# A change to a kernel

A Trainium2 kernel in Tile for eight cores. Each change is traced through the code before it is run; then its result is given, and at the end why.

## The reference

~~~python
import numpy as np
import jax
import jax.numpy as jnp
def _softmax(x, axis=-1):
    return jax.nn.softmax(x, axis=axis)
def _gelu(x):
    return jax.nn.gelu(x, approximate=True)
def _silu(x):
    return jax.nn.silu(x)
def _sigmoid(x):
    return jax.nn.sigmoid(x)
def _layernorm(x, axis=-1, eps=1e-5):
    m = jnp.mean(x, axis=axis, keepdims=True)
    v = jnp.var(x, axis=axis, keepdims=True)
    return (x - m) / jnp.sqrt(v + eps)
def _scatter_add(tgt, idx, src, axis=0):
    return tgt.at[idx].add(src)
def _segment_sum(src, seg, n):
    return jax.ops.segment_sum(src, seg, n)
kernel_name = 'mk_conv_preact_d2_conv_nchw512_fcde54'
def setup_float32(seed: int = 0):
    np.random.seed(seed)
    _w = jnp.asarray
    def _rec_inputs():
        import jax
        import jax.numpy as jnp
        _gk = jax.random.key(0)
        x = -0.0002928 + 1 * jax.random.normal(jax.random.fold_in(_gk, 1), (8, 512, 32, 32), jnp.float32)
        return x
    x = _rec_inputs()
    def _L0_conv_setup():
        import jax, jax.numpy as jnp
        import numpy as np
        N_GROUPS = 32
        N_HEADS = 8
        GN_EPS = 1e-05
        key = jax.random.key(0)
        k1, k2, k3 = jax.random.split(key, 3)
        B, C, H, W = (8, 512, 32, 32)
        x = jax.random.normal(k1, (B, C, H, W), dtype=jnp.float32)
        gn_w = jnp.ones((C,), dtype=jnp.float32)
        gn_b = jnp.zeros((C,), dtype=jnp.float32)
        qkv_w = jax.random.normal(k2, (3 * C, C), dtype=jnp.float32) * 0.02
        qkv_b = jnp.zeros((3 * C,), dtype=jnp.float32)
        proj_w = jax.random.normal(k3, (C, C), dtype=jnp.float32) * 0.02
        proj_b = jnp.zeros((C,), dtype=jnp.float32)
        return {'x': x, 'gn_w': gn_w, 'gn_b': gn_b, 'qkv_w': qkv_w, 'qkv_b': qkv_b, 'proj_w': proj_w, 'proj_b': proj_b}
    _L0_conv_all = _L0_conv_setup()
    _L0_conv_in = {k: v for k, v in _L0_conv_all.items() if k in ('gn_w', 'gn_b', 'qkv_w', 'qkv_b', 'proj_w', 'proj_b', )}
    del _L0_conv_all
    def _L1_conv_setup():
        import jax, jax.numpy as jnp
        import numpy as np
        B, C, H, W = (4, 512, 32, 32)
        HEADS = 8
        EPS = 1e-05
        key = jax.random.key(0)
        ks = jax.random.split(key, 9)
        s = 1.0 / np.sqrt(C)
        return {'x': jax.random.normal(ks[0], (B, C, H, W), dtype=jnp.float32), 'w_q': jax.random.normal(ks[1], (C, C), dtype=jnp.float32) * s, 'w_k': jax.random.normal(ks[2], (C, C), dtype=jnp.float32) * s, 'w_v': jax.random.normal(ks[3], (C, C), dtype=jnp.float32) * s, 'w_head': jax.random.normal(ks[4], (HEADS, HEADS), dtype=jnp.float32) * (1.0 / np.sqrt(HEADS)), 'in_gamma': jnp.ones((HEADS,), dtype=jnp.float32) + 0.1 * jax.random.normal(ks[5], (HEADS,), dtype=jnp.float32), 'in_beta': 0.1 * jax.random.normal(ks[6], (HEADS,), dtype=jnp.float32), 'w_proj': jax.random.normal(ks[7], (C, C), dtype=jnp.float32) * s, 'b_proj': 0.02 * jax.random.normal(ks[8], (C,), dtype=jnp.float32)}
    _L1_conv_all = _L1_conv_setup()
    _L1_conv_in = {k: v for k, v in _L1_conv_all.items() if k in ('w_q', 'w_k', 'w_v', 'w_head', 'in_gamma', 'in_beta', 'w_proj', 'b_proj', )}
    del _L1_conv_all
    return {
        "x": x,
        "L0_conv_gn_w": _L0_conv_in["gn_w"],
        "L0_conv_gn_b": _L0_conv_in["gn_b"],
        "L0_conv_qkv_w": _L0_conv_in["qkv_w"],
        "L0_conv_qkv_b": _L0_conv_in["qkv_b"],
        "L0_conv_proj_w": _L0_conv_in["proj_w"],
        "L0_conv_proj_b": _L0_conv_in["proj_b"],
        "L1_conv_w_q": _L1_conv_in["w_q"],
        "L1_conv_w_k": _L1_conv_in["w_k"],
        "L1_conv_w_v": _L1_conv_in["w_v"],
        "L1_conv_w_head": _L1_conv_in["w_head"],
        "L1_conv_in_gamma": _L1_conv_in["in_gamma"],
        "L1_conv_in_beta": _L1_conv_in["in_beta"],
        "L1_conv_w_proj": _L1_conv_in["w_proj"],
        "L1_conv_b_proj": _L1_conv_in["b_proj"],
    }
def reference_float32(x, L0_conv_gn_w, L0_conv_gn_b, L0_conv_qkv_w, L0_conv_qkv_b, L0_conv_proj_w, L0_conv_proj_b, L1_conv_w_q, L1_conv_w_k, L1_conv_w_v, L1_conv_w_head, L1_conv_in_gamma, L1_conv_in_beta, L1_conv_w_proj, L1_conv_b_proj):
    import jax
    import jax.numpy as jnp
    def _L0_conv_ref(x, gn_w, gn_b, qkv_w, qkv_b, proj_w, proj_b):
        import jax, jax.numpy as jnp
        import numpy as np
        N_GROUPS = 32
        N_HEADS = 8
        GN_EPS = 1e-05
        b, c, h, w = x.shape
        t = h * w
        xf = x.reshape(b, c, t)
        xg = xf.reshape(b, N_GROUPS, c // N_GROUPS * t)
        mean = jnp.mean(xg, axis=-1, keepdims=True)
        var = jnp.var(xg, axis=-1, keepdims=True)
        normed = ((xg - mean) * jax.lax.rsqrt(var + GN_EPS)).reshape(b, c, t)
        normed = normed * gn_w[None, :, None] + gn_b[None, :, None]
        qkv = jnp.einsum('oc,bct->bot', qkv_w, normed) + qkv_b[None, :, None]
        q, k, v = jnp.split(qkv, 3, axis=1)
        ch = c // N_HEADS
        scale = 1.0 / np.sqrt(np.sqrt(ch)).astype(np.float32)
        q = (q * scale).reshape(b * N_HEADS, ch, t)
        k = (k * scale).reshape(b * N_HEADS, ch, t)
        v = v.reshape(b * N_HEADS, ch, t)
        weight = jnp.einsum('bct,bcs->bts', q, k)
        weight = jax.nn.softmax(weight.astype(jnp.float32), axis=-1).astype(q.dtype)
        a = jnp.einsum('bts,bcs->bct', weight, v).reshape(b, c, t)
        out = jnp.einsum('oc,bct->bot', proj_w, xf + a) + proj_b[None, :, None]
        return out.reshape(b, -1, h, w)
    def _L1_conv_ref(x, w_q, w_k, w_v, w_head, in_gamma, in_beta, w_proj, b_proj):
        import jax, jax.numpy as jnp
        import numpy as np
        B, C, H, W = (4, 512, 32, 32)
        HEADS = 8
        EPS = 1e-05
        b, c, h, w = x.shape
        heads = w_head.shape[0]
        hd = c // heads
        t = h * w
        scale = hd ** (-0.5)
        xf = x.reshape(b, c, t)
        q = jnp.einsum('oc,bct->bot', w_q, xf).reshape(b, heads, hd, t)
        k = jnp.einsum('oc,bct->bot', w_k, xf).reshape(b, heads, hd, t)
        v = jnp.einsum('oc,bct->bot', w_v, xf).reshape(b, heads, hd, t)
        attn = jnp.einsum('bhdq,bhdT->bhqT', q, k) * scale
        attn = jnp.einsum('gh,bhqT->bgqT', w_head, attn)
        attn = jax.nn.softmax(attn, axis=-1)
        mean = jnp.mean(attn, axis=(-2, -1), keepdims=True)
        var = jnp.var(attn, axis=(-2, -1), keepdims=True)
        attn = (attn - mean) / jnp.sqrt(var + EPS)
        attn = attn * in_gamma[None, :, None, None] + in_beta[None, :, None, None]
        out = jnp.einsum('bhqT,bhdT->bhqd', attn, v)
        out = out.reshape(b, t, c)
        out = out @ w_proj.T + b_proj
        return out.transpose(0, 2, 1).reshape(b, c, h, w)
    def _gn(v, G=32, eps=1e-5):
        B_, C_, H_, W_ = v.shape
        g = v.reshape(B_, G, C_ // G, H_, W_)
        m = jnp.mean(g, axis=(2, 3, 4), keepdims=True)
        s = jnp.var(g, axis=(2, 3, 4), keepdims=True)
        return ((g - m) / jnp.sqrt(s + eps)).reshape(v.shape)
    def _ln_c(v, eps=1e-6):
        m = jnp.mean(v, axis=1, keepdims=True)
        s = jnp.var(v, axis=1, keepdims=True)
        return (v - m) / jnp.sqrt(s + eps)
    def _ln_t(v, eps=1e-5):
        m = jnp.mean(v, axis=-1, keepdims=True)
        s = jnp.var(v, axis=-1, keepdims=True)
        return (v - m) / jnp.sqrt(s + eps)
    def _to_tokens(v):
        B_, C_, H_, W_ = v.shape
        return v.reshape(B_, C_, H_ * W_).transpose(0, 2, 1)
    def _from_tokens(t, like):
        B_, C_, H_, W_ = like.shape
        return t.transpose(0, 2, 1).reshape(B_, C_, H_, W_)
    x = x + _L0_conv_ref(_gn(x), L0_conv_gn_w, L0_conv_gn_b, L0_conv_qkv_w, L0_conv_qkv_b, L0_conv_proj_w, L0_conv_proj_b)
    x = x + _L1_conv_ref(_gn(x), L1_conv_w_q, L1_conv_w_k, L1_conv_w_v, L1_conv_w_head, L1_conv_in_gamma, L1_conv_in_beta, L1_conv_w_proj, L1_conv_b_proj)
    return x
def setup_inputs():
    return {k: jnp.asarray(v).astype(jnp.bfloat16) for k, v in setup_float32(0).items()}
def reference(**inputs):
    out = reference_float32(**{k: v.astype(jnp.float32) for k, v in inputs.items()})
    return jax.tree.map(lambda v: v.astype(jnp.bfloat16), out)
~~~

## The kernel

This version passes the check below. Lines that stand in the diff are not repeated here, as marked.

~~~python
from concourse import bass, mybir
from concourse.libnrt import PhysicalAddress, get_dma_mask_from_physical, logical_to_physical_core_id
F32 = mybir.dt.float32
BF = mybir.dt.bfloat16
ACTF = mybir.ActivationFunctionType
ALU = mybir.AluOpType
AX = mybir.AxisListType
PE = mybir.EngineType.PE
POOL = mybir.EngineType.Pool
P = 128
C = 512
T = 1024
H = 8
D = 64
CT = C // P
TT = T // P
def input_shard_spec():
    return {"x": (("core_a", "core_b", "hbm"), None, None, None)}
def kernel(tc, ins, outs):
    nc = tc.nc
    out = outs[0]
    x_d = ins["x"].rearrange("b (ct p) h w -> p (b ct) (h w)", p=P)
    const = tc.sbuf_pool(name="const", bufs=1)
    keep = tc.sbuf_pool(name="keep", bufs=1)
    psum = tc.psum_pool(name="psum", bufs=2)
    dram = tc.tile_pool(name="dram", bufs=1, space=bass.MemoryType.DRAM)
    with const as const, keep as keep, psum as psum, dram as dram, tc.manual_schedule(engines={PE}):
        _body(tc, nc, ins, out, x_d, const, keep, psum, dram)
def _body(tc, nc, ins, out, x_d, const, keep, psum, dram):
    mm = nc.tensor.matmul
    dve = nc.vector
    act = nc.scalar
    pool = nc.gpsimd
    def big(name="big"):
        return psum.tile([P, 1024], F32, name=name, tag="big", bufs=3)
    def small(shape, dtype=F32, name="small"):
        return psum.tile(shape, dtype, name=name, tag="small", bufs=2)
    l0_cm = tc.sbuf_pool(name="l0", bufs=1)
# ... lines 39 to 67 stand in the diff
                       pattern=[[-16, 8], [0, 16]], channel_multiplier=1)
# ... lines 69 to 163 stand in the diff
    pool.memset(v1[:, :, :, D : D + 1], 1.0)
    def qk_piece(dst, off, hp, th):
        ps = small([P, 512], name="qk_ps")
        o = off + hp
        for ct in range(CT):
            mm(ps[:], qkvT[:, ct, o * P : o * P + P], xn[:, ct, th * 512 : th * 512 + 512],
               start=ct == 0, stop=ct == CT - 1)
        dve.tensor_scalar(out=dst[:, hp, th * 512 : th * 512 + 512], in0=ps[:], scalar1=qkvb[:, o : o + 1],
                          scalar2=None, op0=ALU.add)
    def v_piece(dst, xin, w, woff, tt, eng):
        ps = small([P, 512], name="v_ps")
        for ct in range(CT):
            mm(ps[:], xin[:, ct, tt * P : tt * P + P], w[:, ct, woff : woff + 512],
               start=ct == 0, stop=ct == CT - 1)
        o = dst[:, tt, :, 0:D]
        i = ps[:].rearrange("p (h d) -> p h d", d=D)
        if eng == 0:
# ... lines 181 to 195 stand in the diff
        ps = small([P, CT, P], BF, name="at_ps")
        for ct in range(CT):
            nc.tensor.transpose(ps[:, ct, :], a_nat[:, tb, ct * P : ct * P + P], ident[:])
        dve.tensor_tensor(out=y0[:, :, tb * P : tb * P + P], in0=ps[:], in1=x1[:, :, tb * P : tb * P + P], op=ALU.add)
    def proj0(ot, th):
        ps = small([P, 512], name="pj_ps")
        sl = slice(th * 512, th * 512 + 512)
        for ct in range(CT):
            mm(ps[:], pjT[:, ct, ot * P : ot * P + P], y0[:, ct, sl], start=ct == 0, stop=ct == CT - 1)
        dve.scalar_tensor_tensor(out=xp[:, ot, sl], in0=ps[:], scalar=pb0[:, ot : ot + 1], in1=x_sb[:, ot, sl],
# ... lines 206 to 227 stand in the diff
        h = 2 * hp + hh
# ... lines 229 to 349 stand in the diff
        for t in range(TT):
            mm(st["po"][:, g, 0 : D + 1], st["e"][:, t, g, :], v2[:, t, 4 * st["grp"] + g, :], start=t == 0, stop=t == TT - 1)
    def sq1(st):
        po = st["po"]
        for g in range(4):
            for t in range(TT):
                mm(po[:, g, D + 1 : D + 2], st["e2"][:, t, g, :], ones_b[:], start=t == 0, stop=t == TT - 1)
        gs = slice(4 * st["grp"], 4 * st["grp"] + 4)
        r = st["r"]
        rr = rall1[:, gs, r]
        dve.reciprocal(out=rr, in_=po[:, :, D])
        dve.tensor_tensor(out=o_nat[:, gs, r, :], in0=po[:, :, 0:D], in1=rr.unsqueeze(2).broadcast_to([P, 4, D]), op=ALU.mult)
# ... lines 362 to 374 stand in the diff
        t = keep.tile([P, 4, 8], F32, name=f"fst{grp}")
        dve.tensor_tensor(out=t[:], in0=rall1[:, gs, :], in1=rall1[:, gs, :], op=ALU.mult)
        dve.tensor_tensor(out=t[:], in0=t[:], in1=sqall[:, gs, :], op=ALU.mult)
        p2 = keep.tile([P, 4], F32, name=f"fp2{grp}")
        dve.tensor_reduce(out=p2[:], in_=t[:], axis=AX.X, op=ALU.add)
        ps = small([P, 4], name="fs_ps")
# ... lines 381 to 387 stand in the diff
        bias = keep.tile([P, CT, 4], F32, name=f"bias{grp}")
        dve.tensor_tensor(out=bias[:], in0=ysum[:, :, gs], in1=cf[:].unsqueeze(1).broadcast_to([P, CT, 4]), op=ALU.mult)
        dve.tensor_tensor(out=bias[:], in0=bias[:], in1=pb1[:].unsqueeze(2).broadcast_to([P, CT, 4]), op=ALU.add)
        xb = keep.tile([P, CT, 4, P], BF, name=f"xb{grp}", tag="w1T1")
        for ot in range(4):
            dve.tensor_tensor(out=xb[:, ot], in0=xp[:, ot, grp * 512 : grp * 512 + 512].rearrange("p (g t) -> p g t", g=4),
                              in1=bias[:, ot, :].unsqueeze(2).broadcast_to([P, 4, P]), op=ALU.add)
        fin[grp] = (al, xb)
    oT = keep.tile([P, CT, 4, P], BF, name="oT", tag="w1T0")
    def fin_tr(grp, g):
        ps = small([P, CT, P], BF, name="ot_ps")
        on = o_nat[:, 4 * grp + g].rearrange("p r d -> p (r d)")
        for ct in range(CT):
            nc.tensor.transpose(ps[:, ct, :], on[:, ct * P : ct * P + P], ident[:])
        copy_any(oT[:, :, g, :], ps[:])
    def fin_proj(grp, ot):
        al, xb = fin[grp]
        if grp not in yo:
            yo[grp] = keep.tile([P, CT, 4, P], BF, name=f"yo{grp}", tag="w1T2")
        ps = small([P, 4, P], name="fp_ps")
        for ct in range(CT):
            mm(ps[:].rearrange("p a b -> p (a b)"), wpT[:, ct, ot * P : ot * P + P],
               oT[:, ct].rearrange("p a b -> p (a b)"), start=ct == 0, stop=ct == CT - 1)
        for g in range(4):
# ... lines 412 to 420 stand in the diff
                rank = arm.logical % 8
                base = arm.logical - rank
                phys = [logical_to_physical_core_id(base + r, arm.node_id_4, trn_type="TRN2") for r in range(8)]
                pa = PhysicalAddress.from_phys(phys[0], node_id=arm.node_id_4)
                mask = get_dma_mask_from_physical(arm.pa.phys, phys[0])
                for k in range(2):
                    cc.remote_dma(recv[k][:, rank].rearrange("p a f -> p (a f)"),
                                  yo[grp][:, 2 * k : 2 * k + 2].rearrange("p a b c -> p (a b c)"),
                                  remote_sem=cc.sems[k], pid=pa.pnc, routing_id=pa.rid, dma_engine_mask=mask)
                if rank == 0:
                    for k in range(2):
                        total = sum(bin(get_dma_mask_from_physical(ph, phys[0])).count("1") for ph in phys)
                        cc.wait_inc(cc.sems[k], total, acquire=[recv[k][:]])
        for k in range(2):
            for j in range(2):
                eng = nc.sync if j % 2 else nc.scalar
                ot = 2 * k + j
                dst = out[:, ot * P : ot * P + P].rearrange("b p h w -> p b (h w)")[:, :, grp * 512 : grp * 512 + 512]
# ... lines 439 to 462 stand in the diff
    for g in range(4):
        av1(prev, g)
    sq1(prev)
    for g in range(4):
        fin_tr(1, g)
    fin_stats(1)
    for ot in range(4):
# ... lines 470 to 474 stand in the diff
~~~

## The check

Each version is built for the chip and then run in the instruction-level simulator with its race detector on. The run must end, and the outputs must be finite and agree with the reference within bounds. A version can fail by a data race, a semaphore race, a deadlock, NaN or inf, wrong values, a read of memory that it has not written, or a refusal by the build. The simulator fills memory that was never written with NaN and refuses most reads of bytes that still belong to an earlier tile. Tile gives a tile its slot at its first write; tiles of one tag take their slots in the order in which the code first writes them, while other ready work may be reordered; a deadlock over slots is found when the kernel is built.

## Change 1, to the kernel above

~~~diff
--- before.py
+++ after.py
@@ -39,29 +39,39 @@
     l0 = l0_cm.__enter__()
     x_sb = l0.tile([P, CT, T], BF, name="x_sb")
     for ct in range(CT):
-        nc.sync.dma_start(out=x_sb[:, ct, :], in_=x_d[:, ct, :])
-    def load_nat(pl, w, n, name, eng):
-        t = pl.tile([P, n, C], BF, name=name)
-        src = w.rearrange("(n p) c -> p n c", p=P)
-        for i in range(0, n, 4):
-            eng.dma_start(out=t[:, i : i + 4, :], in_=src[:, i : i + 4, :])
-        return t
-    def colvec(w, n, name):
-        raw = const.tile([P, n], BF, name=name + "_raw")
-        nc.gpsimd.dma_start(out=raw[:], in_=w.rearrange("(n p) -> p n", p=P))
-        t = const.tile([P, n], F32, name=name)
-        pool.tensor_copy(t[:], raw[:])
-        return t
-    def rowvec(w, n, name):
-        raw = const.tile([P, n], BF, name=name + "_raw")
-        nc.gpsimd.dma_start(out=raw[:], in_=w.rearrange("(o n) -> o n", o=1).broadcast_to([P, n]))
-        t = const.tile([P, n], F32, name=name)
-        pool.tensor_copy(t[:], raw[:])
-        return t
-    ident = const.tile([P, P], BF, name="ident")
-    pool.memset(ident[:], 0.0)
-    pool.affine_select(out=ident[:], in_=ident[:], compare_op=ALU.not_equal, fill=1.0, base=0,
-                       pattern=[[-1, P]], channel_multiplier=1)
+        eng = nc.scalar if ct % 2 else nc.sync
+        eng.dma_start(out=x_sb[:, ct, :], in_=x_d[:, ct, :])
+    qkvT = l0.tile([P, CT, 3 * C], BF, name="qkvT")
+    wq = ins["L0_conv_qkv_w"]
+    for o, n in ((0, 128), (512, 128), (1024, 512), (640, 384), (128, 384)):
+        nc.sync.dma_start_transpose(out=qkvT[:, :, o : o + n], in_=wq[o : o + n, :])
+    pjT = l0.tile([P, CT, C], BF, name="pjT")
+    nc.sync.dma_start_transpose(out=pjT[:], in_=ins["L0_conv_proj_w"][:, :])
+    w1T = []
+    for k in ("L1_conv_w_q", "L1_conv_w_k", "L1_conv_w_v", "L1_conv_w_proj"):
+        t = keep.tile([P, CT, C], BF, name="T" + k, tag=f"w1T{len(w1T)}")
+        nc.sync.dma_start_transpose(out=t[:], in_=ins[k][:, :])
+        w1T.append(t)
+    cols_raw = const.tile([P, 28], BF, name="cols_raw")
+    cols = const.tile([P, 28], F32, name="cols")
+    col = {}
+    off = 0
+    for k, n in (("L0_conv_gn_w", CT), ("L0_conv_gn_b", CT), ("L0_conv_qkv_b", 12), ("L0_conv_proj_b", CT),
+                 ("L1_conv_b_proj", CT)):
+        nc.scalar.dma_start(out=cols_raw[:, off : off + n], in_=ins[k].rearrange("(n p) -> p n", p=P))
+        col[k] = cols[:, off : off + n]
+        off += n
+    rows_raw = const.tile([P, 2, H], BF, name="rows_raw")
+    rows = const.tile([P, 2, H], F32, name="rows")
+    for i, k in enumerate(("L1_conv_in_gamma", "L1_conv_in_beta")):
+        nc.scalar.dma_start(out=rows_raw[:, i, :], in_=ins[k].rearrange("(o n) -> o n", o=1).broadcast_to([P, H]))
+    gam, bet = rows[:, 0, :], rows[:, 1, :]
+    gnw, gnb, qkvb, pb0, pb1 = (col[k] for k in ("L0_conv_gn_w", "L0_conv_gn_b", "L0_conv_qkv_b", "L0_conv_proj_b",
+                                                 "L1_conv_b_proj"))
+    wcol_raw = const.tile([P, H], BF, name="wcol_raw")
+    for h in range(H):
+        src = ins["L1_conv_w_head"][:, h : h + 1].rearrange("g o -> o g").broadcast_to([16, H])
+        nc.scalar.dma_start(out=wcol_raw[16 * h : 16 * h + 16, :], in_=src)
     gmat = const.tile([P, 8, 16], F32, name="gmat")
     pool.memset(gmat[:], 1.0 / 16.0)
     pool.affine_select(out=gmat[:], in_=gmat[:], compare_op=ALU.is_ge, fill=0.0, base=0,
@@ -69,95 +79,73 @@
     pool.affine_select(out=gmat[:], in_=gmat[:], compare_op=ALU.is_ge, fill=0.0, base=15,
                        pattern=[[16, 8], [0, 16]], channel_multiplier=-1)
     gmat2 = gmat[:].rearrange("p a b -> p (a b)")
-    qkvw = load_nat(l0, ins["L0_conv_qkv_w"], 12, "qkvw", nc.scalar)
-    gnw = colvec(ins["L0_conv_gn_w"], CT, "gnw")
-    gnb = colvec(ins["L0_conv_gn_b"], CT, "gnb")
-    qkvb = colvec(ins["L0_conv_qkv_b"], 12, "qkvb")
-    pb0 = colvec(ins["L0_conv_proj_b"], CT, "pb0")
-    pjw = load_nat(l0, ins["L0_conv_proj_w"], 4, "pjw", nc.sync)
-    w1nat = [load_nat(l0, ins[k], 4, k, nc.sync)
-             for k in ("L1_conv_w_q", "L1_conv_w_k", "L1_conv_w_v", "L1_conv_w_proj")]
-    pb1 = colvec(ins["L1_conv_b_proj"], CT, "pb1")
-    gam = rowvec(ins["L1_conv_in_gamma"], H, "gam")
-    bet = rowvec(ins["L1_conv_in_beta"], H, "bet")
-    wcol_raw = const.tile([P, H], BF, name="wcol_raw")
-    for h in range(H):
-        src = ins["L1_conv_w_head"][:, h : h + 1].rearrange("g o -> o g").broadcast_to([16, H])
-        nc.gpsimd.dma_start(out=wcol_raw[16 * h : 16 * h + 16, :], in_=src, )
+    neg_half = const.tile([P, 4], F32, name="neg_half")
+    pool.memset(neg_half[:], -0.5)
+    ident = const.tile([P, P], BF, name="ident")
+    pool.memset(ident[:], 0.0)
+    pool.affine_select(out=ident[:], in_=ident[:], compare_op=ALU.not_equal, fill=1.0, base=0,
+                       pattern=[[-1, P]], channel_multiplier=1)
+    ones_f = const.tile([P, P], F32, name="ones_f")
+    pool.memset(ones_f[:], 1.0)
+    ones_b = const.tile([P, 1], BF, name="ones_b")
+    pool.memset(ones_b[:], 1.0)
+    def rpow(o):
+        n = o.shape[-1]
+        pool.tensor_tensor(out=o, in0=o, in1=neg_half[:, 0:n], op=ALU.pow)
+    def group_sums(mv, ct):
+        m, v = mv[:, ct, 0:1], mv[:, ct, 1:2]
+        dve.scalar_tensor_tensor(out=v, in0=m, scalar=m, in1=v, op0=ALU.mult, op1=ALU.add)
+    def group_mm(mv, ct):
+        ps = small([P, 2], name="gn_ps")
+        mm(ps[:], gmat2, mv[:, ct, :], start=True, stop=True)
+        return ps
+    bst = keep.tile([P, CT, 2, 6], F32, name="bst")
+    mv0 = keep.tile([P, CT, 2], F32, name="mv0")
+    nv0 = keep.tile([P, CT], F32, name="nv0")
+    g0 = keep.tile([P, CT], F32, name="g0")
+    rr0 = keep.tile([P, CT, 2], F32, name="rr0")
+    ab0 = keep.tile([P, CT, 3], F32, name="ab0")
+    xn = l0.tile([P, CT, T], BF, name="xn")
+    x1 = l0.tile([P, CT, T], BF, name="x1")
+    eps = 1e-5
+    for ct in range(CT):
+        for s in range(2):
+            dve.bn_stats(out=bst[:, ct, s, :], in_=x_sb[:, ct, s * 512 : s * 512 + 512])
+        dve.bn_aggr(out=mv0[:, ct, :], in_=bst[:, ct, :, :])
+        group_sums(mv0, ct)
+        ps = group_mm(mv0, ct)
+        m = g0[:, ct : ct + 1]
+        dve.tensor_copy(m, ps[:, 0:1])
+        nv = nv0[:, ct : ct + 1]
+        dve.scalar_tensor_tensor(out=nv, in0=m, scalar=m, in1=ps[:, 1:2], op0=ALU.mult, op1=ALU.subtract)
+        dve.tensor_scalar(out=rr0[:, ct, 0:1], in0=nv, scalar1=-1.0, scalar2=eps, op0=ALU.mult, op1=ALU.add)
+        dve.tensor_scalar(out=rr0[:, ct, 1:2], in0=nv, scalar1=-1.0 - eps, scalar2=eps * eps, op0=ALU.mult, op1=ALU.add)
+        rpow(rr0[:, ct, :])
+    dve.tensor_copy(cols[:], cols_raw[:])
+    for ct in range(CT):
+        c1 = slice(ct, ct + 1)
+        a0, b0, c0 = ab0[:, ct, 0:1], ab0[:, ct, 1:2], ab0[:, ct, 2:3]
+        dve.tensor_tensor(out=a0, in0=rr0[:, ct, 1:2], in1=gnw[:, c1], op=ALU.mult)
+        dve.scalar_tensor_tensor(out=b0, in0=a0, scalar=g0[:, c1], in1=gnb[:, c1], op0=ALU.mult, op1=ALU.subtract)
+        dve.tensor_scalar(out=b0, in0=b0, scalar1=-1.0, scalar2=None, op0=ALU.mult)
+        dve.tensor_scalar(out=xn[:, ct, :], in0=x_sb[:, ct, :], scalar1=a0, scalar2=b0, op0=ALU.mult, op1=ALU.add)
+        dve.scalar_tensor_tensor(out=c0, in0=rr0[:, ct, 0:1], scalar=g0[:, c1], in1=qkvb[:, 8 + ct : 9 + ct],
+                                 op0=ALU.mult, op1=ALU.subtract)
+        pool.tensor_scalar(out=x1[:, ct, :], in0=x_sb[:, ct, :], scalar1=rr0[:, ct, 0:1], scalar2=c0,
+                           op0=ALU.mult, op1=ALU.subtract)
+    dve.tensor_copy(rows[:], rows_raw[:])
     dmod = const.tile([P, 16], F32, name="dmod")
     dve.tensor_reduce(out=dmod[:], in_=ident[:].rearrange("p (h q) -> p q h", q=16), axis=AX.X, op=ALU.add)
     wi = const.tile([P, H, 16], BF, name="wi")
     dve.tensor_tensor(out=wi[:], in0=wcol_raw[:].unsqueeze(2).broadcast_to([P, H, 16]),
                       in1=dmod[:].unsqueeze(1).broadcast_to([P, H, 16]), op=ALU.mult)
-    ones_f = const.tile([P, P], F32, name="ones_f")
-    pool.memset(ones_f[:], 1.0)
-    ones_b = const.tile([P, 1], BF, name="ones_b")
-    pool.memset(ones_b[:], 1.0)
     evac_rr = [0]
     def copy_any(o, i):
         evac_rr[0] += 1
-        if evac_rr[0] % 2:
+        if evac_rr[0] % 8 in (1, 4, 6):
             act.copy(out=o, in_=i)
         else:
             dve.tensor_copy(o, i)
-    def transpose_w(dst, nat, n):
-        for ct in range(CT):
-            for g in range(0, n, 4):
-                ps = small([P, 4, P], BF, name="wt_ps")
-                for i in range(4):
-                    nc.tensor.transpose(ps[:, i, :], nat[:, g + i, ct * P : ct * P + P], ident[:])
-                copy_any(dst[:, ct, g * P : (g + 4) * P].rearrange("p (a b) -> p a b", b=P), ps[:])
-    neg_half = const.tile([P, 4], F32, name="neg_half")
-    pool.memset(neg_half[:], -0.5)
-    def rsqrt_eps(o, v):
-        pool.tensor_scalar(out=o[:], in0=v[:], scalar1=1e-5, scalar2=None, op0=ALU.add)
-        pool.tensor_tensor(out=o[:], in0=o[:], in1=neg_half[:], op=ALU.pow)
-    def group_stats(mv, name):
-        st = keep.tile([P, CT, 2], F32, name=name + "_st")
-        dve.tensor_copy(st[:, :, 0], mv[:, :, 0])
-        dve.tensor_tensor(out=st[:, :, 1], in0=mv[:, :, 0], in1=mv[:, :, 0], op=ALU.mult)
-        dve.tensor_tensor(out=st[:, :, 1], in0=st[:, :, 1], in1=mv[:, :, 1], op=ALU.add)
-        ps = small([P, CT, 2], name=name + "_ps")
-        mm(ps[:].rearrange("p a b -> p (a b)"), gmat2, st[:].rearrange("p a b -> p (a b)"), start=True, stop=True)
-        g = keep.tile([P, CT, 2], F32, name=name + "_g")
-        dve.tensor_copy(g[:], ps[:])
-        m = g[:, :, 0]
-        v = keep.tile([P, CT], F32, name=name + "_v")
-        dve.tensor_tensor(out=v[:], in0=m, in1=m, op=ALU.mult)
-        dve.tensor_tensor(out=v[:], in0=g[:, :, 1], in1=v[:], op=ALU.subtract)
-        r = keep.tile([P, CT], F32, name=name + "_r")
-        rsqrt_eps(r, v)
-        return m, v, r
-    bst = keep.tile([P, CT, 2, 6], F32, name="bst")
-    mv0 = keep.tile([P, CT, 2], F32, name="mv0")
-    for ct in range(CT):
-        for s in range(2):
-            dve.bn_stats(out=bst[:, ct, s, :], in_=x_sb[:, ct, s * 512 : s * 512 + 512])
-        dve.bn_aggr(out=mv0[:, ct, :], in_=bst[:, ct, :, :])
-    qkvT = l0.tile([P, CT, 3 * C], BF, name="qkvT")
-    transpose_w(qkvT, qkvw, 12)
-    m0, v0, r0 = group_stats(mv0, "gn0")
-    sm = keep.tile([P, CT], F32, name="sm")
-    dve.tensor_tensor(out=sm[:], in0=r0[:], in1=r0[:], op=ALU.mult)
-    dve.tensor_tensor(out=sm[:], in0=sm[:], in1=v0[:], op=ALU.mult)
-    rsqrt_eps(sm, sm)
-    a0 = keep.tile([P, CT], F32, name="a0")
-    dve.tensor_tensor(out=a0[:], in0=r0[:], in1=sm[:], op=ALU.mult)
-    dve.tensor_tensor(out=a0[:], in0=a0[:], in1=gnw[:], op=ALU.mult)
-    b0 = keep.tile([P, CT], F32, name="b0")
-    dve.tensor_tensor(out=b0[:], in0=a0[:], in1=m0, op=ALU.mult)
-    dve.tensor_tensor(out=b0[:], in0=gnb[:], in1=b0[:], op=ALU.subtract)
-    xn = l0.tile([P, CT, T], BF, name="xn")
-    for ct in range(CT):
-        dve.tensor_scalar(out=xn[:, ct, :], in0=x_sb[:, ct, :], scalar1=a0[:, ct : ct + 1],
-                          scalar2=b0[:, ct : ct + 1], op0=ALU.mult, op1=ALU.add)
-    c0 = keep.tile([P, CT], F32, name="c0")
-    dve.tensor_tensor(out=c0[:], in0=r0[:], in1=m0, op=ALU.mult)
-    dve.tensor_tensor(out=c0[:], in0=qkvb[:, 8:12], in1=c0[:], op=ALU.subtract)
-    x1 = l0.tile([P, CT, T], BF, name="x1")
-    for ct in range(CT):
-        pool.tensor_scalar(out=x1[:, ct, :], in0=x_sb[:, ct, :], scalar1=r0[:, ct : ct + 1],
-                           scalar2=c0[:, ct : ct + 1], op0=ALU.mult, op1=ALU.add)
     qT = l0.tile([P, CT, T], BF, name="qT")
     kT = l0.tile([P, CT, T], BF, name="kT")
     v1 = l0.tile([P, TT, H, D + 1], BF, name="v1")
@@ -181,15 +169,29 @@
             act.copy(out=o, in_=i)
         else:
             dve.tensor_copy(o, i)
-    for off, dst in ((0, qT), (4, kT)):
+    def wave(jobs, xin, evac, between=()):
+        pss = [big() for _ in jobs]
+        for ct in range(CT):
+            for (w, o), ps in zip(jobs, pss):
+                for th in range(2):
+                    mm(ps[:, th * 512 : th * 512 + 512], w[:, ct, o : o + P], xin[:, ct, th * 512 : th * 512 + 512],
+                       start=ct == 0, stop=ct == CT - 1)
+            if ct < len(between):
+                between[ct]()
+        for i, ps in enumerate(pss):
+            evac(i, ps)
+    def evac_qk0(i, ps):
+        dst, o = ((qT, 0), (kT, 4))[i]
         for th in range(2):
-            qk_piece(dst, off, 0, th)
-    for tt in range(TT):
-        v_piece(v1, xn, qkvT, 2 * C, tt, tt % 2)
+            sl = slice(th * 512, th * 512 + 512)
+            if i == 0:
+                dve.tensor_scalar(out=dst[:, 0, sl], in0=ps[:, sl], scalar1=qkvb[:, o : o + 1], scalar2=None, op0=ALU.add)
+            else:
+                act.activation(dst[:, 0, sl], ps[:, sl], ACTF.Identity, bias=qkvb[:, o : o + 1], scale=1.0)
+    wave([(qkvT, 0), (qkvT, 512)], xn, evac_qk0)
     a_nat = l0.tile([P, TT, C], BF, name="a_nat")
     rall0 = keep.tile([P, H, TT], F32, name="rall0")
     y0 = l0.tile([P, CT, T], BF, name="y0")
-    pjT = l0.tile([P, CT, C], BF, name="pjT")
     xp = keep.tile([P, CT, T], BF, name="xp")
     bst1 = keep.tile([P, CT, 2, 6], F32, name="bst1")
     def a_transpose(tb):
@@ -206,22 +208,21 @@
                                  op0=ALU.add, op1=ALU.add)
         dve.bn_stats(out=bst1[:, ot, th, :], in_=xp[:, ot, sl])
     fillers = {}
-    def add_filler(g, t, fn):
-        fillers.setdefault((g, t), []).append(fn)
+    def add_filler(g, t, fn, *args):
+        fillers.setdefault((g, t), []).append(lambda: fn(*args))
+    for tt in range(TT):
+        add_filler(0, tt // 2, v_piece, v1, xn, qkvT, 2 * C, tt, 1)
     for hp in range(1, 4):
-        for k, (off, dst, th) in enumerate(((0, qT, 0), (4, kT, 0), (4, kT, 1), (0, qT, 1))):
-            add_filler(hp - 1, 2 * k + 1, lambda dst=dst, off=off, hp=hp, th=th: qk_piece(dst, off, hp, th))
-    add_filler(3, 1, lambda: transpose_w(pjT, pjw, 4))
+        add_filler(hp - 1, 1, qk_piece, kT, 4, hp, 0)
+        add_filler(hp - 1, 2, qk_piece, kT, 4, hp, 1)
+        add_filler(hp - 1, 3, qk_piece, qT, 0, hp, 0)
+        add_filler(hp + 2, 1, qk_piece, qT, 0, hp, 1)
     for i in range(4):
-        add_filler(5, 2 * i, lambda i=i: a_transpose(i))
-        add_filler(6, 2 * i, lambda i=i: proj0(i, 0))
-    ep_cm = tc.sbuf_pool(name="ep0", bufs=2)
+        add_filler(4 + (i + 2) // 4, (i + 2) % 4, a_transpose, i)
+        add_filler(5 + (2 * i + 2) // 4, (2 * i + 2) % 4, proj0, i, 0)
+    ep_cm = tc.sbuf_pool(name="ep0", bufs=3)
     ep = ep_cm.__enter__()
     groups = [(qh, hp) for qh in range(2) for hp in range(4)]
-    prev = None
-    def av0(e, qh, h, hh, qb, po):
-        for t in range(TT):
-            mm(po[:, qb, :], e[:, t, hh, qb * P : qb * P + P], v1[:, t, h, :], start=t == 0, stop=t == TT - 1)
     def av0_piece(state, k):
         e, qh, hp = state["e"], state["qh"], state["hp"]
         hh, qb = k // 4, k % 4
@@ -229,121 +230,135 @@
         if qb == 0:
             state["po"] = small([P, 4, D + 1], name="av_ps")
         po = state["po"]
-        av0(e, qh, h, hh, qb, po)
+        for t in range(TT):
+            mm(po[:, qb, :], e[:, t, hh, qb * P : qb * P + P], v1[:, t, h, :], start=t == 0, stop=t == TT - 1)
         if qb == 3:
             r = rall0[:, h, qh * 4 : qh * 4 + 4]
             dve.reciprocal(out=r, in_=po[:, :, D])
             dve.tensor_tensor(out=a_nat[:, qh * 4 : qh * 4 + 4, h * D : h * D + D], in0=po[:, :, 0:D],
                               in1=r.unsqueeze(2).broadcast_to([P, 4, D]), op=ALU.mult)
+    avq = []
     for gi, (qh, hp) in enumerate(groups):
         e = ep.tile([P, TT, 2, 512], BF, name="e0")
-        for t in range(TT):
-            ps = big()
-            for hh in range(2):
-                pr = slice(64 * hh, 64 * hh + 64)
-                mm(ps[:, hh * 512 : hh * 512 + 512], kT[pr, hp, t * P : t * P + P], qT[pr, hp, qh * 512 : qh * 512 + 512],
-                   start=True, stop=True)
-            act.activation(e[:, t, :, :].rearrange("p a b -> p (a b)"), ps[:], ACTF.Exp, scale=0.125)
-            if prev is not None:
-                av0_piece(prev, t)
-            for fn in fillers.get((gi, t), ()):
+        for pr2 in range(4):
+            pss = [big(), big()]
+            for j in range(2):
+                t = 2 * pr2 + j
+                for hh in range(2):
+                    pr = slice(64 * hh, 64 * hh + 64)
+                    mm(pss[j][:, hh * 512 : hh * 512 + 512], kT[pr, hp, t * P : t * P + P],
+                       qT[pr, hp, qh * 512 : qh * 512 + 512], start=True, stop=True)
+                act.activation(e[:, t, :, :].rearrange("p a b -> p (a b)"), pss[j][:], ACTF.Exp, scale=0.125)
+            if gi > 0 and (gi > 1 or pr2 > 0):
+                for _ in range(2):
+                    avq.pop(0)()
+            for fn in fillers.get((gi, pr2), ()):
                 fn()
-        prev = dict(e=e, qh=qh, hp=hp)
-    for t in range(TT):
-        av0_piece(prev, t)
+        st = dict(e=e, qh=qh, hp=hp)
+        avq += [lambda st=st, k=k: av0_piece(st, k) for k in range(TT)]
+    for fn in avq:
+        fn()
     for tb in range(4, 8):
         a_transpose(tb)
+    mv1 = keep.tile([P, CT, 2], F32, name="mv1")
+    mr1 = keep.tile([P, CT, 4], F32, name="mr1")
+    sx = keep.tile([P, CT], BF, name="sx")
+    dsx = keep.tile([P, CT], F32, name="dsx")
+    l1_cm = tc.sbuf_pool(name="l1", bufs=1)
+    def gn1_head(ot):
+        dve.bn_aggr(out=mv1[:, ot, :], in_=bst1[:, ot, :, :])
+        dve.tensor_copy(dsx[:, ot : ot + 1], mv1[:, ot, 0:1])
+        group_sums(mv1, ot)
+    def gn1_tail(ot):
+        ps = group_mm(mv1, ot)
+        m, r, b, nv = (mr1[:, ot, k : k + 1] for k in range(4))
+        dve.tensor_copy(m, ps[:, 0:1])
+        dve.scalar_tensor_tensor(out=nv, in0=m, scalar=m, in1=ps[:, 1:2], op0=ALU.mult, op1=ALU.subtract)
+        dve.tensor_scalar(out=r, in0=nv, scalar1=-1.0, scalar2=eps, op0=ALU.mult, op1=ALU.add)
+        rpow(r)
+        dve.scalar_tensor_tensor(out=b, in0=m, scalar=-1.0, in1=r, op0=ALU.mult, op1=ALU.mult)
+        dve.tensor_scalar(out=x2[:, ot, :], in0=xp[:, ot, :], scalar1=r, scalar2=b, op0=ALU.mult, op1=ALU.add)
+        dve.scalar_tensor_tensor(out=dsx[:, ot : ot + 1], in0=dsx[:, ot : ot + 1], scalar=r, in1=b,
+                                 op0=ALU.mult, op1=ALU.add)
+        dve.tensor_scalar(out=sx[:, ot : ot + 1], in0=dsx[:, ot : ot + 1], scalar1=float(T), scalar2=None, op0=ALU.mult)
+    x2 = keep.tile([P, CT, T], BF, name="x2", tag="x2o")
     for ot in range(4):
         proj0(ot, 1)
+        gn1_head(ot)
+        if ot >= 2:
+            gn1_tail(ot - 2)
     ep_cm.__exit__(None, None, None)
-    w1T = [keep.tile([P, CT, C], BF, name=f"w1T{i}", tag=f"w1T{i}") for i in range(4)]
-    for i in range(4):
-        transpose_w(w1T[i], w1nat[i], 4)
-    mv1 = keep.tile([P, CT, 2], F32, name="mv1")
-    for ct in range(CT):
-        dve.bn_aggr(out=mv1[:, ct, :], in_=bst1[:, ct, :, :])
-    m1, _, r1 = group_stats(mv1, "gn1")
-    b1 = keep.tile([P, CT], F32, name="b1")
-    dve.tensor_tensor(out=b1[:], in0=r1[:], in1=m1, op=ALU.mult)
-    dve.tensor_scalar(out=b1[:], in0=b1[:], scalar1=-1.0, scalar2=None, op0=ALU.mult)
     l0_cm.__exit__(None, None, None)
-    l1_cm = tc.sbuf_pool(name="l1", bufs=1)
     l1 = l1_cm.__enter__()
-    x2 = l1.tile([P, CT, T], BF, name="x2", tag="x2o")
-    for ct in range(CT):
-        dve.tensor_scalar(out=x2[:, ct, :], in0=xp[:, ct, :], scalar1=r1[:, ct : ct + 1],
-                          scalar2=b1[:, ct : ct + 1], op0=ALU.mult, op1=ALU.add)
-    qbd = l1.tile([P, CT, 8, 8, 2, 16], BF, name="qbd")
-    pool.memset(qbd[0:64, :, :, :, 1, :], 0.0)
-    pool.memset(qbd[64:128, :, :, :, 0, :], 0.0)
+    q2 = l1.tile([P, CT, T], BF, name="q2")
     k2 = l1.tile([P, CT, T], BF, name="k2")
     v2 = l1.tile([P, TT, H, D + 1], BF, name="v2")
     pool.memset(v2[:, :, :, D : D + 1], 1.0)
-    for j in range(4):
-        for th in range(2):
-            ps = small([P, 512], name="k2_ps")
+    w1jobs = [(k2, 1, 0), (q2, 0, 0), (k2, 1, 1), (q2, 0, 1), (k2, 1, 2), (q2, 0, 2), (k2, 1, 3), (q2, 0, 3)]
+    def wave1(js, between=()):
+        def evac(i, ps):
+            dst, _, j = js[i]
+            if i % 2:
+                act.copy(out=dst[:, j, :], in_=ps[:])
+            else:
+                dve.tensor_copy(dst[:, j, :], ps[:])
+        wave([(w1T[w], j * P) for _, w, j in js], x2, evac, between)
+    wave1(w1jobs[0:3], [lambda: gn1_tail(2), lambda: gn1_tail(3)])
+    for a in range(3, 8):
+        wave1(w1jobs[a : a + 1])
+    wpT = w1T[3]
+    ysum = keep.tile([P, CT, H], F32, name="ysum")
+    def ysum_piece():
+        vs_ps = small([P, H], name="vs_ps")
+        for hh in range(2):
+            for g in range(H):
+                for ct in range(CT):
+                    mm(vs_ps[64 * hh : 64 * hh + 64, g : g + 1], w1T[2][:, ct, g * D : g * D + D], sx[:, ct : ct + 1],
+                       start=ct == 0, stop=ct == CT - 1)
+        vs = keep.tile([P, H], BF, name="vs")
+        dve.tensor_copy(vs[:], vs_ps[:])
+        ys_ps = small([P, CT, H], name="ys_ps")
+        for ot in range(4):
             for ct in range(CT):
-                mm(ps[:], w1T[1][:, ct, j * P : j * P + P], x2[:, ct, th * 512 : th * 512 + 512],
-                   start=ct == 0, stop=ct == CT - 1)
-            act.copy(out=k2[:, j, th * 512 : th * 512 + 512], in_=ps[:])
-        ps = big()
-        for th in range(2):
-            for ct in range(CT):
-                mm(ps[:, th * 512 : th * 512 + 512], w1T[0][:, ct, j * P : j * P + P], x2[:, ct, th * 512 : th * 512 + 512],
-                   start=ct == 0, stop=ct == CT - 1)
-        for hh in range(2):
-            pr = slice(64 * hh, 64 * hh + 64)
-            dve.tensor_copy(qbd[pr, j, :, :, hh, :], ps[pr, :].rearrange("p (hi lo r) -> p r hi lo", lo=16, r=8))
-    for tt in range(TT):
-        v_piece(v2, x2, w1T[2], 0, tt, tt % 2)
-    wpT = w1T[3]
-    sx = keep.tile([P, CT], BF, name="sx")
-    dsx = keep.tile([P, CT], F32, name="dsx")
-    dve.tensor_tensor(out=dsx[:], in0=mv1[:, :, 0], in1=m1, op=ALU.subtract)
-    dve.scalar_tensor_tensor(out=sx[:], in0=dsx[:], scalar=float(T), in1=r1[:], op0=ALU.mult, op1=ALU.mult)
-    vs_ps = small([P, H], name="vs_ps")
-    for hh in range(2):
-        for g in range(H):
-            for ct in range(CT):
-                mm(vs_ps[64 * hh : 64 * hh + 64, g : g + 1], w1T[2][:, ct, g * D : g * D + D], sx[:, ct : ct + 1],
-                   start=ct == 0, stop=ct == CT - 1)
-    vs = keep.tile([P, H], BF, name="vs")
-    dve.tensor_copy(vs[:], vs_ps[:])
-    ysum = keep.tile([P, CT, H], F32, name="ysum")
-    ys_ps = small([P, CT, H], name="ys_ps")
-    for ot in range(4):
-        for ct in range(CT):
-            mm(ys_ps[:, ot, :], wpT[:, ct, ot * P : ot * P + P], vs[:], start=ct == 0, stop=ct == CT - 1)
-    dve.tensor_copy(ysum[:], ys_ps[:])
+                mm(ys_ps[:, ot, :], wpT[:, ct, ot * P : ot * P + P], vs[:], start=ct == 0, stop=ct == CT - 1)
+        dve.tensor_copy(ysum[:], ys_ps[:])
     s_keep = l1.tile([P, 4, 8, T], BF, name="s_keep")
-    o_nat = l1.tile([P, H, 8, D], BF, name="o_nat", tag="x2o")
+    o_nat = keep.tile([P, H, 8, D], BF, name="o_nat", tag="x2o")
     rall1 = keep.tile([P, H, 8], F32, name="rall1")
     sqall = keep.tile([P, H, 8], F32, name="sqall")
     sp_cm = tc.sbuf_pool(name="sp", bufs=2)
     sp = sp_cm.__enter__()
+    sn_cm = tc.sbuf_pool(name="sn", bufs=4)
+    sn = sn_cm.__enter__()
     ep1_cm = tc.sbuf_pool(name="ep1", bufs=2)
     ep1 = ep1_cm.__enter__()
     s_of = {}
-    def s_piece(r, hi):
+    def s_piece(r, hp):
         if r not in s_of:
             s_of[r] = s_keep[:, r] if r < 4 else sp.tile([P, 8, T], BF, name="s_tmp")
-        ps = big()
+        pss = [big(), big()]
         for th in range(2):
-            for j in range(4):
-                mm(ps[32 * j : 32 * j + 32, th * 512 : th * 512 + 512], qbd[:, j, r, hi, :, :].rearrange("p a b -> p (a b)"),
-                   k2[:, j, th * 512 : th * 512 + 512], start=True, stop=True, tile_position=(0, 32 * j))
-        copy_any(s_of[r][:, hi, :], ps[:])
+            for hh in range(2):
+                pr = slice(64 * hh, 64 * hh + 64)
+                mm(pss[hh][:, th * 512 : th * 512 + 512], q2[pr, hp, r::8], k2[pr, hp, th * 512 : th * 512 + 512],
+                   start=True, stop=True)
+        nat = sn.tile([P, 2, T], BF, name="s_nat")
+        for hh in range(2):
+            copy_any(nat[:, hh, :], pss[hh][:])
+            h = 2 * hp + hh
+            nc.sync.dma_start(out=s_of[r][16 * h : 16 * h + 16, :, :],
+                              in_=nat[:, hh, :])
     def mix_piece(e, r, grp, tp):
         ps = big()
-        psv = ps[:].rearrange("p (t g q) -> p t g q", t=2, g=4)
+        psv = ps[:].rearrange("p (t g lo hi) -> p t g lo hi", t=2, g=4, hi=8)
         for t in range(2):
             for hi in range(8):
-                mm(psv[:, t, :, hi * 16 : hi * 16 + 16], s_of[r][:, hi, (2 * tp + t) * P : (2 * tp + t) * P + P],
+                mm(psv[:, t, :, :, hi], s_of[r][:, hi, (2 * tp + t) * P : (2 * tp + t) * P + P],
                    wi[:, 4 * grp : 4 * grp + 4, :], start=True, stop=True)
         act.activation(e[:, 2 * tp : 2 * tp + 2, :, :].rearrange("p t g q -> p (t g q)"), ps[:], ACTF.Exp, scale=0.125)
-    def sq_piece(e, e2, half):
+    def sq_piece(e, e2, half, eng):
         s = slice(4 * half, 4 * half + 4)
-        dve.tensor_tensor(out=e2[:, s], in0=e[:, s], in1=e[:, s], op=ALU.mult)
+        eng.tensor_tensor(out=e2[:, s], in0=e[:, s], in1=e[:, s], op=ALU.mult)
     def av1(st, g):
         if "po" not in st:
             st["po"] = small([P, 4, D + 2], name="av1_ps")
@@ -362,13 +377,13 @@
         dve.tensor_copy(sqall[:, gs, r], po[:, :, D + 1])
     units = [(r, g) for r in (4, 5, 6, 7) for g in (0, 1)] + [(r, 0) for r in range(4)] + [(r, 1) for r in range(4)]
     s_sched = {}
-    for i in range(8):
-        r, g = units[i]
-        nr = r + 1 if r < 7 else 0
-        s_sched[i] = [(nr, 4 * g + k) for k in range(4)]
-    for i in range(8, 11):
-        s_sched[i] = [(units[i][0] + 1, k) for k in range(8)]
+    s_list = [(r, hp) for r in (0, 6, 7, 1, 2, 3) for hp in range(4)]
+    n_of = [2] * 8 + [3, 3, 2]
+    for i, n in enumerate(n_of):
+        s_sched[i] = s_list[:n]
+        s_list = s_list[n:]
     fin = {}
+    recvs = []
     yo = {}
     def fin_stats(grp):
         gs = slice(4 * grp, 4 * grp + 4)
@@ -381,7 +396,8 @@
         mm(ps[:], ones_f[:], p2[:], start=True, stop=True)
         al = keep.tile([P, 4], F32, name=f"al{grp}")
         dve.tensor_scalar(out=al[:], in0=ps[:], scalar1=1.0 / (T * T), scalar2=-1.0 / (T * T), op0=ALU.mult, op1=ALU.add)
-        rsqrt_eps(al, al)
+        dve.tensor_scalar(out=al[:], in0=al[:], scalar1=eps, scalar2=None, op0=ALU.add)
+        rpow(al[:])
         dve.tensor_tensor(out=al[:], in0=al[:], in1=gam[:, gs], op=ALU.mult)
         cf = keep.tile([P, 4], F32, name=f"cf{grp}")
         dve.scalar_tensor_tensor(out=cf[:], in0=al[:], scalar=-1.0 / T, in1=bet[:, gs], op0=ALU.mult, op1=ALU.add)
@@ -412,9 +428,11 @@
             dve.scalar_tensor_tensor(out=yo[grp][:, ot, g, :], in0=ps[:, g, :], scalar=al[:, g : g + 1], in1=xb[:, ot, g, :],
                                      op0=ALU.mult, op1=ALU.add)
     def send(grp):
-        recv = [sp.tile([P, 8, 2, 512], BF, name=f"recv{grp}{k}", tag="s_tmp") for k in range(2)]
-        for t in recv:
-            pool.memset(t[:], 0.0)
+        if not recvs:
+            recvs.extend(sp.tile([P, 8, 2, 512], BF, name=f"recv{k}", tag="s_tmp") for k in range(2))
+            for q in recvs:
+                pool.memset(q[:], 0.0)
+        recv = recvs
         with tc.collective(replica_groups=[list(range(8))], shared_outs=[t[:] for t in recv], sems=2,
                            alternate_barrier_sems=True) as cc:
             for arm in tc.SwitchCoreId([POOL], n=256):
@@ -439,24 +457,32 @@
                 eng.dma_start(out=dst, in_=recv[k][:, :, j, :])
     tail = {13: [lambda: fin_stats(0)] + [lambda g=g: fin_tr(0, g) for g in range(4)],
             14: [lambda ot=ot: fin_proj(0, ot) for ot in range(4)] + [lambda: send(0)]}
-    for hi in range(8):
-        s_piece(4, hi)
+    for hp in range(4):
+        s_piece(4, hp)
+        if hp < 2:
+            for tt in range(2):
+                v_piece(v2, x2, w1T[2], 0, 2 * hp + tt, tt % 2)
+    for hp in range(4):
+        s_piece(5, hp)
+        v_piece(v2, x2, w1T[2], 0, 4 + hp, hp % 2)
     prev = None
     for i, (r, grp) in enumerate(units):
         e = ep1.tile([P, TT, 4, P], BF, name="e1")
         e2 = ep1.tile([P, TT, 4, P], BF, name="e2")
-        ss = s_sched.get(i, [])
+        ss = list(s_sched.get(i, []))
         for tp in range(4):
             mix_piece(e, r, grp, tp)
             if tp % 2 == 1:
-                sq_piece(e, e2, tp // 2)
-            n = len(ss) // 4
-            for a in ss[tp * n : tp * n + n]:
-                s_piece(*a)
+                sq_piece(e, e2, tp // 2, pool if tp == 1 and ss else dve)
+            if ss and tp in (0, 2) or len(ss) > (tp < 2):
+                s_piece(*ss.pop(0))
             if prev is not None:
                 av1(prev, tp)
+        assert not ss
         if prev is not None:
             sq1(prev)
+        if i == 1:
+            ysum_piece()
         for fn in tail.get(i, ()):
             fn()
         prev = dict(e=e, e2=e2, r=r, grp=grp)
@@ -470,5 +496,6 @@
         fin_proj(1, ot)
     send(1)
     ep1_cm.__exit__(None, None, None)
+    sn_cm.__exit__(None, None, None)
     sp_cm.__exit__(None, None, None)
     l1_cm.__exit__(None, None, None)
~~~

### Trace

1. The diff, hunk by hunk.
- Head: x loads go on two queues. Weights arrive through `dma_start_transpose` into `qkvT`, `pjT` and tags w1T0 to w1T3. Biases are packed into `cols` [P,28] and `rows` [P,2,8].
- Norm 0 becomes per-ct, using `rr0`, `ab0`, `rpow`.
- `wave` holds up to three "big" PSUM tiles. `v_piece` becomes a filler of group 0.
- Filler keys go from (gi, t of 8) to (gi, pr2 of 4). ep0 gets 3 slots, and AV work goes through the queue `avq`.
- Norm 1 is split into head and tail. `x2` and `o_nat` share tag x2o in `keep`. `q2` replaces `qbd`.
- `s_piece` goes through `s_nat` (pool sn, 4 slots) and a DMA; `mix_piece` reorders columns; `s_sched` is rebuilt.
- `recvs` is allocated once, and `rpow` serves `fin_stats`.

2. Packed vectors. The widths 4+4+12+4+4 fill all 28 columns. `dve.tensor_copy(cols[:], cols_raw[:])` comes after the five DMAs in the code and before the first read of `gnw`. `rows` is copied before `gam` and `bet` are read. `neg_half` is memset before the first `rpow`, whose widths are 2, 1 and 4, all within its four columns.

3. Norm 0 algebra. `nv = m*m - E[x^2] = -var`. The second column is var(1+eps)+eps². The earlier product r0·rsqrt(r0²·var+eps) equals 1/sqrt(var+eps(var+eps)), the same expression. `c0 = r0*m - qkvb` is subtracted from `x*r0`, which gives the old x1. The signs agree.

4. Weight transposes. Rows 0–127, 512–639, 1024–1535, 640–1023 and 128–511 cover all 1536. The dtype is two bytes, the row counts are multiples of 16 and every transpose is on the sync queue. The Trainium skill's DMA page warns that transposes on two streams corrupt each other; here there is one stream. How the builder maps [512, n] onto [P, CT, n] is not printed, so nothing is rested on it.

5. PSUM space. "big" is 3 slots of 4 KiB, six banks; "small" is 2 slots, one bank each. The total is eight. `wave1(w1jobs[0:3])` holds three bigs while `gn1_tail` takes a small. That fits.

6. Can an open `av_ps` starve the fillers? One small slot stays open from k=0 to k=3, and at (5,1) two fillers follow each other. They reuse the other slot after its DVE evacuation, neither needing the open tile. The block closes.

7. The AV queue by hand. Pops happen under `if gi > 0 and (gi > 1 or pr2 > 0)`, two at a time, before the fillers of that pr2. After gi=0 the queue holds 8. gi=1 pops six (k0–5 of group 0), leaving 2, then gains 8, making 10. gi=2 pops k6 and k7 of group 0 at pr2=0 and k0–5 of group 1 after. gi=3 pops the tail of group 1 and k0–5 of group 2. So group g finishes only at gi=g+2, pr2=0. With three ep0 slots, e of group g+3 is written after that, so the slots are safe. v1 is complete during gi=0, before the first AV at (1,1).

8. Do the `a_transpose` fillers wait for that lag? They are added with `add_filler(4 + (i + 2) // 4, (i + 2) % 4, a_transpose, i)`: i=0 at (4,2), i=1 at (4,3), i=2 at (5,0), i=3 at (5,1). Token blocks 0–3 need all four qh=0 groups. Group 3 has hp=3, heads 6 and 7. By step 7 its pieces go: k0,1 at (4,1); k2,3 at (4,2); k4,5 at (4,3); k6,7 at (5,0).

9. Consequence. `a_nat[:, qh*4 : qh*4+4, h*D : h*D+D]` is written only at `qb == 3`, that is k=3 (head 6, columns 384–447) and k=7 (head 7, columns 448–511). At (4,2) the pop of k=3 precedes the filler, so head 6 is in place. Head 7 is written at (5,0). `a_transpose(0)` at (4,2) and `a_transpose(1)` at (4,3) transpose `a_nat[:, tb, ct*P : ct*P+P]`; for ct=3 that is columns 384–511, of which 448–511 have no writer yet.

10. Could anything reorder it right? Tile orders a read after the writes traced before it; the head 7 write is traced later, so it becomes a write after the read. PE is under `manual_schedule`, which keeps the transpose before the k=4..7 matmuls. Nothing else writes `a_nat`, and no memset exists. l0 has one slot per tag and `a_nat` is a fresh name, so those bytes are unwritten. Tiles 2 and 3 come at or after (5,0), after the pop, and are sound. Tiles 4–7 follow the full drain. The earlier code had group 3 fully drained in gi=4 and transposed at gi=5.

11. Remaining places, briefly. `s_piece`: row m of `s_nat` is token 8m+r. The DMA into 16 partitions × 8 puts m=8·lo+hi, and `mix_piece` writes column lo·8+hi, so m is restored and the `o_nat` rows keep their meaning. Both DMA sides take partitions from dim 0.

12. `s_sched`: 2×8+3+3+2=24 matches 6×4 entries. For n=3 the pops fall at tp 0, 1, 2; for n=2 at 0 and 2, so `assert not ss` holds. r=6 starts at unit 2, after r=4's units 0 and 1 have been mixed; r=7 starts at unit 4, after r=5's units 2 and 3.

13. L1 SBUF in bytes per partition. l1: 8192+8192+8320+65536=90240; sp 32768; sn 16384; ep1 32768. keep: 16384+8192+8192, plus about 2240 of small tiles; const about 1984. The sum is 209152, against about 208 KiB, leaving about 3,700. It fits.

14. `recvs` reuse in the second collective depends partly on lines not printed, and comes long after gi=4.

15. Weighing. The head 7 read in steps 8 to 10 happens on every schedule and far before anything in L1. The simulator has NaN in those bytes, so the fault may also be reported as NaN passing through the transpose into `y0`. The first event is the read of unwritten SBUF, so the forecast is a failure of that kind, with NaN as its nearest alternative.

Verdict before the run: it reads memory that it has not written, or goes out of bounds (chance of passing: 4 in 100).

### Result

The version produced NaN or inf.

~~~text
concourse.bass_interp.WorkerFailure: Worker process crashed during simulation: 1 (exit code 1), 2 (exit code 1), 3 (exit code 1), 4 (exit code 1), 5 (exit code 1), 6 (exit code 1), 7 (exit code 1), 8 (exit code 1)
Worker 1 raised bass_rust.NonfiniteError: at_ps_798 has 8192 nan elements, 12.5%
(The other workers' errors are in this exception's `raised`, and on stderr.)
~~~

## Trying a fix

Steps 8 to 10 hold the fault. The 8192 NaNs in `at_ps_798` are 128 partitions times head 7's 64 columns, 12.5% of 128 × 512. `a_transpose(0)` and `a_transpose(1)` must follow the pops at (5,0); moving those fillers keeps the new AV queue.

~~~diff
--- before.py
+++ after.py
@@ -219,5 +219,5 @@
         add_filler(hp + 2, 1, qk_piece, qT, 0, hp, 1)
     for i in range(4):
-        add_filler(4 + (i + 2) // 4, (i + 2) % 4, a_transpose, i)
+        add_filler(5, i // 3, a_transpose, i)
         add_filler(5 + (2 * i + 2) // 4, (2 * i + 2) % 4, proj0, i, 0)
     ep_cm = tc.sbuf_pool(name="ep0", bufs=3)
~~~

Transposes 0 to 2 now run at (5,0), after k=6 and k=7 of group 3 have closed `av_ps`, so no small tile is open. Transpose 3 stays at (5,1), and `proj0(0, 0)` still follows at (5,2). Slot use at (5,1) is unchanged from a version that built. The main risk is a later fault that the NaN hid, chiefly in the `s_nat` DMAs or the reuse of `recvs` by the second collective. Chance of passing: 85 in 100.

The patched version passed the check.

The run confirms that moving the transposes behind the pops at (5,0) cures the fault, though not on a chip, where the patched version was not run. It gives up the early slots (4,2) and (4,3). One reading needs correcting: "128 partitions times head 7's 64 columns" fits the source `a_nat`; in `at_ps` the transpose makes that 64 partitions by 128 tokens. No other printed filler needs mending.

## Why change 1 failed

Tile orders a read only after the writes traced before it, as its tracking of tile accesses in traced order gives. The head 7 write is traced later, so no wait covers it. Before the change group 3 was drained in gi=4.

On a chip the harm is real (not run): under `manual_schedule` both transposes precede head 7's last matmuls (k=7), so `y0` would take leftover SBUF bytes for 64 channels of 256 tokens.

The trace in hindsight. The fault was found by steps 8 to 10, but the forecast kind missed: the result is NaN.

Step 15 missed in "the forecast is a failure of that kind", a read of unwritten memory. No refusal came, and the NaN was reported in `at_ps` itself, before `y0`.

Step 7 is false where it says "group g finishes only at gi=g+2, pr2=0". Groups 6 and 7 have no such gi; ten pieces drain after the loop through `for fn in avq`.

Step 10 is too wide where it says that the transpose stays "before the k=4..7 matmuls". That holds for `a_transpose(0)`; at (4,3) the pops of k=4 and k=5 precede `a_transpose(1)`, and only k=6 and k=7 follow it. Head 7's columns are still written only at k=7, so the finding stands.

Step 14 is false where it says "depends partly on lines not printed": the whole of `send` is printed, between the kernel and the diff. Step 4 left the builder's mapping open and step 14 the reuse of `recvs`; the patched version's pass settles both for the simulator only.

To carry over. When work moves into a lagging queue, count the pops to find where each producer's last piece runs, and compare that place with every filler that reads its output.
